# A change to a kernel

A Trainium2 kernel in Tile. Each change is traced through the code before it is run; then its result is given, and at the end why.

## The inputs

From the reference program:

~~~python
kernel_name = 'mk_adaln_ffn_d1_seqx_r4_1ecc4f'
~~~

The reference program's inputs, by name, type and shape:

~~~text
x: float32 [8, 256, 1024]
itok_B_2_6: int32 [8]
L0_cond_W_gate: float32 [2752, 1024]
L0_cond_W_up: float32 [2752, 1024]
L0_cond_W_down: float32 [1024, 2752]
L0_cond_A_gate: float32 [1, 16, 16, 1024]
L0_cond_B_gate: float32 [1, 16, 2752, 16]
L0_cond_A_up: float32 [1, 16, 16, 1024]
L0_cond_B_up: float32 [1, 16, 2752, 16]
L0_cond_A_down: float32 [1, 16, 16, 2752]
L0_cond_B_down: float32 [1, 16, 1024, 16]
L0_ffn_W_gate: float32 [1024, 8]
L0_ffn_b_gate: float32 [8]
L0_ffn_W_e: float32 [8, 1024, 1024]
L0_ffn_b_e: float32 [8, 1024]
~~~

## The kernel

This version passes the check below. Parts that the changes do not touch are left out, as marked.

~~~python
from contextlib import ExitStack
import concourse.bass as bass
import concourse.tile as tile
from concourse import mybir
from concourse.masks import make_identity
from concourse._compat import with_exitstack
F32 = mybir.dt.float32
I32 = mybir.dt.int32
BF16 = mybir.dt.bfloat16
F16 = mybir.dt.float16
AF = mybir.ActivationFunctionType
ALU = mybir.AluOpType
AX = mybir.AxisListType
P = 128
PSUM = bass.MemoryType.PSUM
B, S, H, F = 8, 256, 1024, 2752
R, RANK = 16, 16
E, TOP_K = 8, 2
T = B * S
KC = H // P
TH = T // 2
NB = 512
NTH = TH // P
FC = F // P
TAIL = FC
TW = F - FC * P
GROUPS = [[FC - 1, TAIL]] + [list(range(c, c + 4)) for c in range(0, FC - 1, 4)]
GW = [sum(TW if c == TAIL else P for c in g) for g in GROUPS]
C_OFF, C_MASK = 0, 2
C_TAIL = C_MASK + 2
C_TRI = C_TAIL + 4
C_IOTA = C_TRI + E * E
C_TOK = C_IOTA + P
C_BASE = C_TOK + T // P
C_END = C_BASE + E
C_THR = C_END + E
C_ROW = C_THR + T // P
C_SPARE = C_ROW + 1
NJ = 5
NPOS = E * NJ
C_ALL = C_SPARE + NPOS + 1
SPARE = (NJ + 1) * P
ROOM = NJ * P
NOV = max((TOP_K * T - k * ROOM) // P + k for k in range(TOP_K, TOP_K * T // ROOM + 1))
WB = KC // 2 * NB
FAR = 1 << 13
HALF = P // 2
@with_exitstack
def tile_lora_glu_then_moe(ctx: ExitStack, tc: tile.TileContext, a: dict, out: bass.AP):
    nc = tc.nc
    const = ctx.enter_context(tc.tile_pool(name="const", bufs=1))
    dramp = ctx.enter_context(tc.tile_pool(name="rows", bufs=1, space=bass.MemoryType.DRAM))
    xp = ctx.enter_context(tc.tile_pool(name="x", bufs=1))
    c0 = ctx.enter_context(ExitStack())
    wp = c0.enter_context(tc.tile_pool(name="w", bufs=2))
    up = c0.enter_context(tc.tile_pool(name="u", bufs=2))
    lp = c0.enter_context(tc.tile_pool(name="lora", bufs=1))
    lp2 = c0.enter_context(tc.tile_pool(name="lora2", bufs=1))
    actp = c0.enter_context(tc.tile_pool(name="act", bufs=2))
    condp = c0.enter_context(tc.tile_pool(name="cond", bufs=1))
    psp = ctx.enter_context(tc.tile_pool(name="ps", bufs=8, space=PSUM))
    def psum(name):
        return psp.tile([P, NB], F32, tag="ps", name=name)
    add, sub = ALU.add, ALU.subtract
    def vop(dst, x, y, op):
        nc.vector.tensor_tensor(dst, x, y, op)
    def pop(dst, x, y, op):
        nc.gpsimd.tensor_tensor(dst, x, y, op)
    xt = {}
    def load_x(h, eng, blocks):
        for kh, q in blocks:
            xt[h, kh, q] = xp.tile([P, KC // 2, NB], F32, tag=f"x{kh}{q}", name=f"x{h}_{kh}{q}")
            eng.dma_start(
                xt[h, kh, q].rearrange("p k t -> p (k t)"), a["xq"][h * 4 + kh * 2 + q]
            )
    def sums_x(h):
        t1, t2, t3 = (
            xp.tile([P, KC // 2, NB], F32, tag=f"xt{i}", name=f"xt{h}_{i}") for i in (1, 2, 3)
        )
        b11, b12, b21, b22 = (xt[h, kh, q] for kh, q in ((0, 0), (0, 1), (1, 0), (1, 1)))
        vop(t1, b12, b11, sub)
        vop(t2, b22, t1, sub)
        vop(t3, b22, b12, sub)
        xt[h, "ops"] = (b11, b21, b22, t1, t2, t3)
        return b12, b21, t2
    def last_sum_x(h, s):
        b12, b21, t2 = s
        vop(b12, b21, t2, sub)
        xt[h, "ops"] += (b12,)
    gu_w, d_w = {}, {}
    def sums_w(kind, raw, n, name):
        a11, a12, a22, a21 = (raw[:, i, :n] for i in range(4))
        s2, s3, s4 = (
            wp.tile([P, 2 * P if kind == "d" else NB], F32, tag=f"{kind}s{i}", name=f"{name}_s{i}", bufs=1)[:, :n]
            for i in (2, 3, 4)
        )
        pop(s3, a11, a21, sub)
        pop(a21, a21, a22, add)
        pop(s2, a21, a11, sub)
        pop(s4, a12, s2, sub)
        return a11, a12, a22, a21, s2, s3, s4
    def load_gu(h, c):
        raw = wp.tile([P, 4, NB], F32, tag="gu", name=f"wgu{h}_{c}")
        if c == TAIL:
            nc.sync.dma_start(
                raw.rearrange("p i n -> p (i n)")[:, : KC * P], a["W_tail"]
            )
            gu_w[h, c] = raw
            return
        nc.sync.dma_start(raw.rearrange("p i n -> p (i n)"), a["W_gu"][c])
        gu_w[h, c] = sums_w("gu", raw, NB, f"wgu{h}_{c}")
    def load_d(h, g, i):
        n = len(GROUPS[g]) // 2 * P
        raw = wp.tile([P, 4, 2 * P], F32, tag="d", name=f"wd{h}_{g}_{i}")
        nc.sync.dma_start(
            raw.rearrange("p i n -> p (i n)")[:, : 4 * n], a[f"W_d{g}"][i]
        )
        raw = raw.rearrange("p i n -> p (i n)")[:, : 4 * n].rearrange("p (i n) -> p i n", n=n)
        d_w[h, g, i] = sums_w("d", raw, n, f"wd{h}_{g}_{i}")
    idx = const.tile([P, 2], I32, name="idx")
    nc.scalar.dma_start(idx, a["idx"])
    ctab = const.tile([P, C_ALL], F32, name="ctab")
# ... lines 123 to 126 left out
    utri = const.tile([P, P], BF16, name="utri")
    nc.scalar.dma_start(utri, a["utri"])
    comb = const.tile([P, P], F32, name="comb")
    nc.scalar.dma_start(comb, a["comb"])
    wgate = const.tile([P, KC * E + 32 - E], F32, name="wgate")
    nc.scalar.dma_start(wgate, a["W_router"])
    bgate = const.tile([P, E], F32, name="bgate")
    nc.scalar.dma_start(bgate, a["b_router"].partition_broadcast(P))
    ident = const.tile([P, P], F32, name="ident")
    make_identity(nc, ident)
    ones = const.tile([P, P], BF16, name="ones")
    nc.vector.memset(ones, 1.0)
    cond_rows = dramp.tile([T, H], F32, name="cond_rows")
    idf = const.tile([P, 2], F32, name="idf")
    wrap = const.tile([P, 2], F32, name="wrap")
# ... lines 142 to 145 left out
    rowf = const.tile([P, 2, 2], F32, name="rowf")
    rowi = const.tile([P, 2, 2], I32, name="rowi")
# ... lines 148 to 153 left out
    def gather(dst, table, row):
        return nc.gpsimd.indirect_dma_start(
            out=dst,
            out_offset=None,
            in_=table,
            in_offset=bass.IndirectOffsetOnAxis(ap=row, axis=0),
        )
    def masked(dst, src):
        nc.vector.tensor_tensor(
            dst.rearrange("p (b s) -> p b s", s=S),
            src.rearrange("p (b s) -> p b s", s=S),
            ctab[:, C_MASK : C_MASK + 2].unsqueeze(2).to_broadcast([P, 2, S]),
            ALU.mult,
        )
    lora = {}
    def load_lora_gu(h):
        lora[h, "raw"] = lp.tile([P, H], F32, tag="raw", name=f"raw_gu{h}")
        gather(lora[h, "raw"], a["A_gu"], rows["gu", h])
    def load_lora_d(h):
        lora[h, "bd"] = lp2.tile([P, H], F32, tag="bd", name=f"bd{h}")
        gather(lora[h, "bd"], a["B_d"], rows["d", h])
    def load_lora_group(h, g):
        w = GW[g]
        t = lp.tile([P, NB], F32, tag="bgu", name=f"bgu{h}_{g}", bufs=2)[:, :w]
        gather(t, a[f"B_gu{g}"], rows["gu", h])
        lora[h, "bgu", g] = t
        t = lp.tile([P, NB], F32, tag="ad", name=f"ad{h}_{g}")[:, :w]
        gather(t, a[f"A_d{g}"], rows["d", h])
        lora[h, "ad", g] = t
    def lora_aT(h):
        raw = lora[h, "raw"]
        aT = lora[h, "aT"] = lp.tile([P, KC, P], F32, tag="aT", name=f"aT{h}")
        for k0 in range(0, KC, 4):
            ps = psum(f"ps_aT{h}_{k0}")
            for k in range(4):
                nc.tensor.transpose(
                    ps[:, k * P : (k + 1) * P], raw[:, (k0 + k) * P : (k0 + k + 1) * P], ident
                )
            nc.scalar.copy(aT[:, k0 : k0 + 4, :].rearrange("p k r -> p (k r)"), ps)
    def lora_t(h):
# ... lines 194 to 205 left out
        lora[h, "t"] = lp.tile([P, NB], F32, tag="t", name=f"t{h}")
        masked(lora[h, "t"], ps)
    def lora_rows(banks, w, t):
        for q in range(4):
            strip = slice(32 * q, 32 * q + 32)
            nc.tensor.matmul(
                banks[q],
                w[q][strip, :],
                t[strip, :],
                start=False,
                stop=True,
                skip_group_check=True,
            )
    def products(name, A, X, n, between=None):
        def prod(label, ai, xi, bank=None, stop=True):
            ps = psum(f"ps_{name}{label}") if bank is None else bank
            for j in range(n):
                nc.tensor.matmul(
                    ps,
                    A(ai, j),
                    X(xi, j),
                    start=(j == 0 and bank is None),
                    stop=(j == n - 1 and stop),
                    skip_group_check=True,
                )
            return ps
        p1 = prod("1", 0, 0, stop=False)
        u2 = up.tile([P, NB], F32, tag="u2", name=f"u2_{name}")
        nc.scalar.copy(u2, p1)
        p5 = prod("5", 3, 3, stop=False)
        if between is not None:
            between()
        p6 = prod("6", 4, 4)
        vop(u2, p6, u2, add)
        p7 = prod("7", 5, 5)
        u3 = up.tile([P, NB], F32, tag="u3", name=f"u3_{name}")
        vop(u3, p7, u2, add)
        vop(u2, p5, u2, add)
        prod("2", 1, 1, bank=p1, stop=False)
        p4 = prod("4", 2, 6, stop=False)
        p3 = prod("3", 6, 2, stop=False)
        return p1, p3, p4, p5, u3, u2
    acts = {}
    def act_tile(h, c, q):
        acts[h, c, q] = actp.tile([P, NB], F32, tag=f"a{q}", name=f"a{h}_{c}_{q}", bufs=6)
        return acts[h, c, q]
    def gate(sg, g):
        nc.scalar.activation(sg, g, AF.Sigmoid)
        vop(sg, g, sg, ALU.mult)
    def gate_up(h, g, c, between=None):
        bgu = lora[h, "bgu", g]
        at = GROUPS[g].index(c) * P
        t = lora[h, "t"] if (h, "t") in lora else None
        if c == TAIL:
            return gate_up_tail(h, g, bgu[:, at : at + TW])
        A, X = gu_w.pop((h, c)), xt[h, "ops"]
        X = lambda i, j: xt[h, "ops"][i][:, j, :]
        p1, p3, p4, p5, u3, u4 = products(
            f"gu{h}_{c}", lambda i, j: A[i][:, j * P : (j + 1) * P], X, KC // 2, between
        )
        lora_rows((p1, p3, p4, p5), [bgu[:, at : at + P]] * 4, lora[h, "t"])
        for q, (lo, hi) in enumerate((((None, p1), (p4, u3)), ((p3, u4), (p5, u3)))):
            sg = up.tile([P, NB], F32, tag=f"sg{q}", name=f"sg{h}_{c}_{q}")
            if q == 0:
                gate(sg, p1)
                c21 = up.tile([P, NB], F32, tag="c21", name=f"c21_{h}_{c}", bufs=1)
                vop(c21, p4, u3, add)
                vop(act_tile(h, c, q), c21, sg, ALU.mult)
            else:
                vop(u4, p3, u4, add)
                vop(u3, p5, u3, add)
                gate(sg, u4)
                vop(act_tile(h, c, q), u3, sg, ALU.mult)
    def gate_up_tail(h, g, bgu):
        w = gu_w.pop((h, TAIL)).rearrange("p i n -> p (i n)")
        for q in range(2):
            b = lp2.tile([P, 2, TW], F32, tag="btail", name=f"btail{h}_{q}")
            for m in range(2):
                col = C_TAIL + 2 * m + q
                nc.vector.tensor_scalar(b[:, m, :], bgu, ctab[:, col : col + 1], None, ALU.mult)
            ps = psum(f"ps_tail{h}_{q}")
            for k in range(KC):
# ... lines 288 to 297 left out
            sg = up.tile([P, NB], F32, tag=f"sg{q}", name=f"sgt{h}_{q}")
            gate(sg[:TW], ps[:TW])
            u = up.tile([P, NB], F32, tag="u3", name=f"ut{h}_{q}")
            nc.scalar.copy(u[:TW], ps[TW:])
            t = act_tile(h, TAIL, q)
            nc.gpsimd.memset(t[TW:], 0.0)
            vop(t[:TW], u[:TW], sg[:TW], ALU.mult)
    sums_a = {}
    def act_sums(h, g, j):
        n = len(GROUPS[g]) // 2
        ca, cb = GROUPS[g][j], GROUPS[g][j + n]
        b11, b12, b21, b22 = acts[h, ca, 0], acts[h, ca, 1], acts[h, cb, 0], acts[h, cb, 1]
        t1, t2, t3, t4 = (
            actp.tile([P, NB], F32, tag=f"at{i}", name=f"at{h}_{g}_{j}_{i}") for i in range(4)
        )
        vop(t1, b12, b11, sub)
        vop(t2, b22, t1, sub)
        vop(t3, b22, b12, sub)
        vop(t4, b21, t2, sub)
        sums_a[h, g, j] = (b11, b21, b22, t1, t2, t3, t4)
    def lora_adT(h, g):
        raw, chunks = lora[h, "ad", g], GROUPS[g]
        aT = lora[h, "adT", g] = lp2.tile([P, 4, 64], F32, tag="adT", name=f"adT{h}_{g}")
        ps = psum(f"ps_adT{h}_{g}").rearrange("p (j r) -> p j r", r=P)
        full = len(chunks) - (chunks[-1] == TAIL)
        for j, c in enumerate(chunks):
            w = TW if c == TAIL else P
            nc.tensor.transpose(ps[:w, j, :], raw[:, j * P : j * P + w], ident)
        nc.scalar.copy(aT[:, :full, :], ps[:, :full, :64])
        if full < len(chunks):
            nc.gpsimd.memset(aT[TW:, full, :], 0.0)
            nc.scalar.copy(aT[:TW, full, :], ps[:TW, full, :64])
    def lora_td(h, g):
# ... lines 331 to 343 left out
        if g == 0:
            lora[h, "td"] = lp.tile([P, NB], F32, tag="td", name=f"td{h}")
            nc.vector.tensor_copy(lora[h, "td"], ps)
        else:
            vop(lora[h, "td"], ps, lora[h, "td"], add)
    def lora_td_all(h):
        ps = psum(f"ps_tds{h}")
        nc.tensor.matmul(ps, comb, lora[h, "td"], start=True, stop=True)
        masked(lora[h, "td"], ps)
    cond = {}
    def down(h, g, i, between=None):
        n, last = len(GROUPS[g]) // 2, g == len(GROUPS) - 1
        A = d_w.pop((h, g, i))
        p1, p3, p4, p5, u3, u4 = products(
            f"d{h}_{g}_{i}",
            lambda ai, j: A[ai][:, j * P : (j + 1) * P],
            lambda xi, j: sums_a[h, g, j][xi],
            n,
            between,
        )
        if g == 0:
            for o in range(2):
                for q in range(2):
                    cond[h, 2 * i + o, q] = condp.tile(
                        [P, NB], F32, tag=f"cond{2 * i + o}_{q}", name=f"cond{h}_{2 * i + o}_{q}"
                    )
        d11, d12, d21, d22 = (cond[h, 2 * i + o, q] for o in range(2) for q in range(2))
        if last:
            bd, td = lora[h, "bd"], lora[h, "td"]
            lo, hi = (bd[:, (2 * i + o) * P : (2 * i + o + 1) * P] for o in range(2))
            lora_rows((p1, p3, p4, p5), (lo, lo, hi, hi), td)
        if g == 0:
            nc.scalar.copy(d11, p1)
            vop(d12, p3, u4, add)
            vop(d21, p4, u3, add)
            vop(d22, p5, u3, add)
            return
        vop(d11, p1, d11, add)
        for d, u in ((d12, u4), (d21, u3), (d22, u3)):
            pop(d, d, u, add)
        for d, ps in ((d12, p3), (d21, p4), (d22, p5)):
            vop(d, ps, d, add)
    sel = const.tile([P, 2, NTH, E], BF16, name="sel")
    def router_part(h, i):
        ps = psum(f"ps_route{h}_{i}")
        for q in range(4):
            c = 2 * i + q // 2
            nc.tensor.matmul(
                ps[32 * q : 32 * q + 32, :], wgate[:, c * E : c * E + 32], cond[h, c, q % 2], start=True, stop=True
            )
        if i == 0:
            lora[h, "lgT"] = up.tile([P, NB], F32, tag="c21", name=f"lgT{h}", bufs=1)
            nc.vector.tensor_copy(lora[h, "lgT"], ps)
        else:
            vop(lora[h, "lgT"], ps, lora[h, "lgT"], add)
    def router(h):
        ps = psum(f"ps_logit{h}")
        for c in range(4):
            nc.tensor.transpose(
                ps[:, c * P : (c + 1) * P], lora[h, "lgT"][:, c * P : (c + 1) * P], ident
            )
        parts = ps.rearrange("p (c m q e) -> p q c m e", m=2, q=2, e=32)
        lg = const.tile([P, 2, 4, E], F32, tag="lg", name=f"lg{h}")
        nc.vector.tensor_tensor(
            lg,
            parts[:, :, :, 0, :E],
            bgate.unsqueeze(1).unsqueeze(1).to_broadcast([P, 2, 4, E]),
            add,
        )
        nc.vector.tensor_tensor(lg, parts[:, :, :, 1, :E], lg, add)
        lg = lg.rearrange("p q c e -> p (q c) e")
        full = [P, NTH, E, E]
        own = lg.unsqueeze(3).to_broadcast(full)
        other = lg.unsqueeze(2).to_broadcast(full)
        beats, ties = (
            up.tile([P, NB], F32, tag=tag, name=f"{tag}cmp{h}").rearrange(
                "p (t e j) -> p t e j", e=E, j=E
            )
            for tag in ("u2", "u3")
        )
        tri = ctab[:, C_TRI:C_IOTA].rearrange("p (e j) -> p e j", j=E)
        nc.vector.tensor_tensor(beats, other, own, ALU.is_gt)
        nc.vector.tensor_tensor(ties, other, own, ALU.is_equal)
        nc.vector.tensor_tensor(ties, ties, tri.unsqueeze(1).to_broadcast(full), ALU.mult)
        nc.vector.tensor_tensor(beats, beats, ties, ALU.add)
        rank = const.tile([P, NTH, E], F32, tag="rank", name=f"rank{h}")
        nc.vector.tensor_reduce(rank, beats, AX.X, ALU.add)
        nc.vector.tensor_scalar(sel[:, h], rank, float(TOP_K), 1.0, ALU.is_lt, ALU.mult)
    cnt = const.tile([P, 2, E], F32, name="cnt")
    base1 = const.tile([P, E], F32, name="base1")
    NK = TOP_K * NTH
    def behind(ins, others):
        for o in others:
            tc.add_manual_dep(
                ins.ins,
                o.ins.name,
                mybir.DependencyInfo(mybir.DependencyClass.NoSync, mybir.DependencyReason.DATA),
                reason="this goes first",
            )
    def small(shape, name, dt=F32, tag=None):
        return const.tile(shape, dt, tag=tag or name, name=name)
    def lower_higher(pos):
        slot = small([P, TOP_K, NTH], "slot")
        both = small([P, NTH], "both")
        nc.vector.tensor_reduce(slot[:, 1, :], pos, AX.X, ALU.max)
        nc.vector.tensor_reduce(both, pos, AX.X, ALU.add)
        vop(slot[:, 0, :], both, slot[:, 1, :], sub)
        return slot.rearrange("p k t -> p (k t)")
    def tokens(h, slot, n, tile_tags, lanes, pool=up):
        def onehot(tag, name):
            return pool.tile([P, 2 * NB], F16, tag=tag, name=name, bufs=2)
        tilei = small([P, NK], "tilei", I32)
        tilef = small([P, NK], "tilef")
        lane = small([P, NK], "lane")
        nc.vector.tensor_copy(tilei, slot)
        nc.vector.tensor_scalar(tilei, tilei, 7, None, ALU.arith_shift_right)
        nc.vector.tensor_copy(tilef, tilei)
        nc.vector.scalar_tensor_tensor(lane, tilef, -float(P), slot, ALU.mult, add)
        tile1, tok1 = (
            onehot(tag, f"{nm}{h}_{n}")[:, : NK * n].rearrange("p (k t) -> p k t", t=n)
            for nm, tag in zip(("tile1", "tok1"), tile_tags)
        )
        iota = ctab[:, C_IOTA : C_IOTA + P]
        nc.vector.tensor_tensor(
            tile1,
            tilef.unsqueeze(2).to_broadcast([P, NK, n]),
            iota[:, :n].unsqueeze(1).to_broadcast([P, NK, n]),
            ALU.is_equal,
        )
        number = ctab[:, C_TOK + h * NTH : C_TOK + (h + 1) * NTH]
        pop(
            tok1.rearrange("p (k t) n -> p k t n", k=TOP_K),
            tile1.rearrange("p (k t) n -> p k t n", k=TOP_K),
            number.unsqueeze(1).unsqueeze(3).to_broadcast([P, TOP_K, NTH, n]),
            ALU.mult,
        )
        lane1 = {}
        for c in range(0, NK, 8):
            lane1[c] = onehot(lanes[c // 8], f"lane{h}_{n}_{c}").rearrange(
                "p (k t) -> p k t", t=P
            )
            nc.vector.tensor_tensor(
                lane1[c],
                lane[:, c : c + 8].unsqueeze(2).to_broadcast([P, 8, P]),
                iota.unsqueeze(1).to_broadcast([P, 8, P]),
                ALU.is_equal,
            )
        def product(first=()):
            bank = psum(f"ps_token{h}_{n}")[:, :n]
            for k in range(NK):
                ins = nc.tensor.matmul(
                    bank,
                    lane1[k // 8 * 8][:, k % 8, :],
                    tok1[:, k, :],
                    start=(k == 0),
                    stop=(k == NK - 1),
                )
                if k == 0:
                    behind(ins, first)
            return bank, ins
        return product
    token0 = const.tile([P, NPOS], F32, name="token0")
    gidx = const.tile([P, NPOS], I32, name="gidx")
    sidx = const.tile([P, NPOS], I32, name="sidx")
    parts = const.tile([P, 4], I32, name="parts")
    gidx0, sidx0, gidx1, sidx1 = (parts[:, i : i + 1] for i in range(4))
    cnti = const.tile([P, E + 1], I32, name="cnti")
    def indices(g, s, token, spare):
        n = token.shape[-1]
        nc.vector.tensor_scalar(g, token, -1.0, 0.0, add, ALU.max)
        empty = small([P, NPOS], "empty")[:, :n]
        nc.vector.scalar_tensor_tensor(empty, token, 1.0, spare, ALU.is_lt, ALU.mult)
        return nc.vector.scalar_tensor_tensor(s, token, -1.0, empty, add, add)
    def places(h, first=()):
        s2 = sel[:, h].rearrange("p t e -> p (t e)")
        ps = psum(f"ps_place{h}")[:, : NTH * E]
        ins = nc.tensor.matmul(ps, utri, s2, start=True, stop=False, skip_group_check=True)
        behind(ins, first)
        for d in range(1, NTH):
            nc.tensor.matmul(
# ... lines 524 to 529 left out
            )
        slots = small([P, NTH, E], "lg")
        base = base1 if h else ctab[:, C_BASE : C_BASE + E]
        vop(
            slots,
# ... lines 535 to 539 left out
    def route(h, first=(), middle=()):
        slots = places(h, first)
        pc = psum(f"ps_count{h}")[:, :E]
        for t in range(NTH):
            last = nc.tensor.matmul(pc, ones, sel[:, h, t, :], start=(t == 0), stop=(t == NTH - 1))
        for part in middle:
            last = part([last])
        full = [P, NTH, E]
        end = ctab[:, C_END : C_END + E]
        pos = small(full, "rank")
        vop(pos, slots, end.unsqueeze(1).to_broadcast(full), ALU.is_ge)
        nc.vector.scalar_tensor_tensor(pos, pos, float(FAR), slots, ALU.mult, add)
        vop(pos, pos, sel[:, h], ALU.mult)
        slot = lower_higher(pos)
        spare = ctab[:, C_SPARE : C_SPARE + NPOS + 1]
        if h == 0:
            vop(base1, pc, ctab[:, C_BASE : C_BASE + E], add)
            nc.vector.tensor_copy(cnt[:, 0], pc)
            nc.vector.tensor_scalar(
                cnti[:, E:], cnt[:, 0, :1], float(P), 1.0, ALU.is_lt, ALU.mult
            )
            product = tokens(h, slot, NPOS, ("sg0", "sg1"), ("sg0", "sg1"))
            def rest():
                nc.vector.tensor_copy(token0, product()[0])
                indices(gidx0, sidx0, token0[:, :1], spare[:, :1])
            return rest
        bank, last = tokens(h, slot, NPOS, ("u3", "u3"), ("u2", "u2"))([last])
        token = small([P, NPOS], "token")
        vop(token, bank, token0, add)
        ins = indices(gidx, sidx, token, spare[:, :NPOS])
        ins2 = nc.vector.tensor_tensor(cnt[:, 1], pc, cnt[:, 0], add)
        behind(ins2, [ins])
        nc.vector.tensor_copy(cnti[:, :E], cnt[:, 1])
        second = small([P, 1], "second")
        behind(nc.vector.tensor_copy(second, bank[:, :1]), [ins2])
        indices(gidx1, sidx1, second, spare[:, NPOS:])
        return last
    def rows_part(h, i, first=()):
        for t in range(0, NTH, 2):
            ps = psum(f"ps_row{h}_{i}_{t}")
            for u in range(2):
                for o in range(2):
                    ins = nc.tensor.transpose(
                        ps[:, (2 * u + o) * P : (2 * u + o + 1) * P],
                        cond[h, 2 * i + o, t // 4][:, (t % 4 + u) * P : (t % 4 + u + 1) * P],
                        ident,
                    )
                    if t + u + o == 0:
                        behind(ins, first)
            tag = f"{'a' if h else 'sg'}{t // 2 % 2}"
            bufs = 6 if h else 2
            row = (actp if h else up).tile(
                [P, 2, 2 * P], F32, tag=tag, name=f"row{h}_{i}_{t}", bufs=bufs
            )
            nc.scalar.copy(row.rearrange("p u c -> p (u c)"), ps)
            t0 = h * TH + t * P
            nc.sync.dma_start(
                cond_rows[t0 : t0 + 2 * P, 2 * i * P : (2 * i + 2) * P].rearrange(
                    "(u p) c -> p u c", p=P
                ),
                row,
            )
        return ins
    W, WS, bias = {}, {}, {}
    W[0] = None
    def load_e(e):
        m = e % 2
        if m == 0 and W[0] is None:
            W[0] = {
                (kh, nh): xp.tile([P, WB], F32, tag=f"x{kh}{nh}", name=f"we_{kh}{nh}")
# ... lines 610 to 612 left out
            WS[0] = [xp.tile([P, WB], F32, tag=f"xt{i}", name=f"ws_{i}") for i in (1, 2, 3)]
# ... lines 614 to 616 left out
        ]
    def sums_e(e, which, first=()):
        b11, b12, b21, b22 = (W[e % 2][kh, nh] for kh in range(2) for nh in range(2))
        t = WS[e % 2]
        for i in which:
            x, y = ((b12, b11), (b22, t[0]), (b22, b12), (b21, t[1]))[i]
            behind(nc.vector.tensor_tensor(t[i], x, y, sub), first)
    lo, hi = slice(0, HALF), slice(HALF, P)
    adds, earlier = [], []
    issued = []
    def indirect(dst, src, col):
        return nc.gpsimd.indirect_dma_start(
            out=dst,
            out_offset=None,
            in_=src,
            in_offset=bass.IndirectOffsetOnAxis(ap=col, axis=0),
        )
    def relu(dst, src):
        nc.scalar.activation(dst, src, AF.Relu, scale=1.0 / TOP_K)
    def rows_transposed(g, gT, st, i):
        for k0 in range(0, KC, 4):
            ps = psum(f"ps_g{i}_{k0}")
            for k in range(4):
                nc.tensor.transpose(
                    ps[:, k * P : (k + 1) * P], g[:, (k0 + k) * P : (k0 + k + 1) * P], ident
                )
            nc.scalar.copy(gT[:, k0 : k0 + 4, :].rearrange("p k t -> p (k t)"), ps)
        if st is None:
            return gT
        a11, a12, a21, a22 = (
            gT[:, kh * 4 : kh * 4 + 4, rows] for rows in (lo, hi) for kh in range(2)
        )
        s1, s2, s3, s4 = (st[:, i] for i in range(4))
        vop(s1, a21, a22, add)
        vop(s2, s1, a11, sub)
        vop(s3, a11, a21, sub)
        issued.append(nc.vector.tensor_tensor(s4, a12, s2, sub))
        return a11, a12, a22, s1, s2, s3, s4
    def strassen(i, A, blocks, t, b1, b0, new, first=()):
        a11, a12, a22, s1, s2, s3, s4 = A
        b11, b12, b21, b22 = (blocks[kh, nh] for kh in range(2) for nh in range(2))
        t1, t2, t3, t4 = t
        px, py, pz, pw = (psum(f"ps_{n}{i}") for n in "xyzw")
        one = [(px[lo], a11, b11, k, k == 0, True) for k in range(4)]
        one += [(py[lo], s4, b22, k, k == 0, k == 3) for k in range(4)]
        one += [(pz[lo], s3, t3, k, k == 0, k == 1) for k in (0, 1)]
        one += [(px[lo], a12, b21, k, False, k == 3) for k in range(4)]
        two = [(py[hi], s1, t1, k, k == 0, k == 3) for k in range(4)]
        two += [(pz[hi], s2, t2, k, k == 0, k == 3) for k in range(4)]
        two += [(pw[hi], s3, t3, k, k == 2, k == 3) for k in (2, 3)]
        two += [(px[hi], a22, t4, k, k == 0, k == 3) for k in range(4)]
        u, v, y = new("u"), new("v"), new("y")
        for n, pair in enumerate(zip(one, two)):
            for dst, w, x, k, start, stop in pair:
                ins = nc.tensor.matmul(
                    dst,
                    w[:, k, :],
                    x[:, k * NB : (k + 1) * NB],
                    start=start,
                    stop=stop,
                    skip_group_check=True,
                )
                if n == 0:
                    behind(ins, first)
            if n == 3:
                vop(u[lo], px[lo], b1[lo], add)
        vop(u[lo], pz[hi], u[lo], add)
        vop(v[lo], py[hi], u[lo], add)
        vop(u[lo], pz[lo], u[lo], add)
        vop(v[hi], pw[hi], u[lo], add)
        z1 = new("z1")
        vop(z1, py, v, add)
        relu(y[:, NB:], z1)
        z0 = new("z0")
        vop(z0, px, b0, add)
        vop(z0[hi], z0[hi], v[hi], add)
        relu(y[:, :NB], z0)
        return y
    def sum_bias(dst, b, first=()):
        b0, b1 = b[:, :NB], b[:, NB:]
        behind(nc.vector.tensor_copy(dst[lo], b0[lo]), first)
        behind(nc.vector.tensor_tensor(dst[hi], b0[hi], b1[hi], sub), first)
    def add_rows(y, n, col):
        added = nc.gpsimd.indirect_dma_start(
            out=out,
            out_offset=bass.IndirectOffsetOnAxis(ap=col[:n], axis=0),
            in_=y[:n],
            in_offset=None,
            compute_op=ALU.add,
        )
        for w in earlier:
            tc.add_manual_dep(
                added.ins,
                w.ins.name,
                mybir.DependencyInfo(mybir.DependencyClass.Sync, mybir.DependencyReason.DATA),
                reason="the output's rows",
            )
        for w in adds:
            tc.declare_no_dep(added.ins, w.ins, reason="other tokens of the same expert")
        behind(added, issued)
        return added
    pre = {}
    def pre_loads():
        rows = wp.tile([P, 4, NB], F32, tag="gu", name="pre_rows").rearrange("p i n -> p (i n)")
        pre["g"], pre["gT"] = rows[:, :H], rows[:, H:].rearrange("p (k t) -> p k t", t=P)
        pre["b"] = lp.tile([P, H], F32, tag="raw", name="pre_b")
        indirect(pre["g"], cond_rows[:TH, :], gidx0)
        nc.scalar.dma_start(pre["b"], a["b_e"][:1, :].partition_broadcast(P))
    def pre_sums():
        pre["b0"] = up.tile([P, NB], F32, tag="sg0", name="pre_b0")
        sum_bias(pre["b0"], pre["b"])
    def pre_rows():
        t4 = wp.tile([P, 4, NB], F32, tag="gu", name="pre_t4").rearrange("p i n -> p (i n)")
        WS[0].append(t4)
        sums_e(0, (3,))
        st = lp.tile([P, 4, KC // 2, HALF], F32, tag="aT", name="pre_s")
        pre["A"] = rows_transposed(pre["g"], pre["gT"], st, "pre")
        issued.clear()
    def pre_tile(first):
        tags = {"u": ("bgu", 2), "v": ("bgu", 2), "z1": ("ad", 1), "z0": ("t", 1)}
        def new(kind):
            if kind == "y":
                return pre["g"]
            tag, bufs = tags[kind]
            return lp.tile([P, NB], F32, tag=tag, name=f"pre_{kind}", bufs=bufs)
        y = strassen("pre", pre["A"], W[0], WS[0], pre["b"][:, NB:], pre["b0"], new, first)
        return add_rows(y, P, sidx0)
    load_lora_gu(0)
    NG, NI = len(GROUPS), KC // 2
    x_sums = {}
    for h in range(2):
        done = set()
        def group_loads(g):
            if g < NG and (h, "bgu", g) not in lora:
                load_lora_group(h, g)
        def one_gate_up(g, c, between=None):
            if c in done or c == TAIL:
                return
            done.add(c)
            if (h, c) not in gu_w:
                load_gu(h, c)
            gate_up(h, g, c, between)
        def begin():
            if h == 0:
                lora_aT(h)
            lora_t(h)
            load_gu(h, TAIL)
            gate_up_tail(h, 0, lora[h, "bgu", 0][:, P : P + TW])
            last_sum_x(h, x_sums[h])
            if h == 1:
                finish(0)
        def finish(h):
            router_part(h, NI - 1)
            router(h)
            rows_part(h, NI - 1)
        for g, chunks in enumerate(GROUPS):
            group_loads(g)
# ... lines 774 to 786 left out
            for j in range(len(chunks) // 2):
                act_sums(h, g, j)
            last = g == NG - 1
            if h == 0 and g == 1:
                earlier[:] = [
                    tc.keep_in_program_order(nc.gpsimd.dma_start(o, x))
                    for o, x in ((out[:T, :], a["x"]), (out[T:, :], a["x"][:SPARE, :]))
                ]
                load_lora_gu(1)
            if h == 0 and last:
                load_x(1, nc.gpsimd, ((0, 0), (0, 1), (1, 1), (1, 0)))
            for i in range(NI):
                load_d(h, g, i)
                def between():
                    if i == 0:
                        lora_td_all(h)
                    else:
                        router_part(h, i - 1)
                        if h == 0:
                            rows_part(h, i - 1)
                down(h, g, i, between if last else None)
                if h == 1 and g == 1:
                    if i == 0:
                        tokens0 = route(0)
                    elif i == 2:
                        tokens0()
                if h == 1 and last:
                    if i == 0:
                        load_e(0)
                        pre_loads()
                        sums_e(0, (0,))
                        pre_sums()
                    elif i == 1:
                        sums_e(0, (2, 1))
                    elif i == 2:
                        pre_rows()
                if h == 0 and last and i == 1:
                    lora_aT(1)
                    x_sums[1] = sums_x(1)
                if h == 0 and last and i == 2:
                    load_gu(1, GROUPS[0][0])
            if h == 0 and last:
                load_lora_d(1)
    router_part(1, NI - 1)
    router(1)
    last = rows_part(1, 0, [rows_part(1, NI - 1)])
    last = route(1, [last], [lambda first, i=i: rows_part(1, i, first) for i in (1, 2)])
    adds.append(pre_tile([last]))
    c0.close()
    wep = ctx.enter_context(tc.tile_pool(name="we", bufs=1))
    gp = ctx.enter_context(tc.tile_pool(name="gathered", bufs=3))
    pools = (gp, wep)
    braw = [pools[m].tile([P, H], F32, name=f"b{m}", bufs=1) for m in range(2)]
    bsum = [pools[m].tile([P, NB], F32, name=f"bsum{m}", bufs=1) for m in range(2)]
    W[1] = {
        (kh, nh): wep.tile([P, WB], F32, name=f"we1_{kh}{nh}") for nh in range(2) for kh in range(2)
    }
    WS[0][3] = gp.tile([P, WB], F32, name="ws_4", bufs=1)
    WS[1] = [wep.tile([P, WB], F32, name=f"ws1_{i}") for i in range(4)]
    def load_bias(e):
        nc.sync.dma_start(braw[e % 2], a["b_e"][e : e + 1, :].partition_broadcast(P))
    gathered = {}
    def load_rows(i, col):
        gathered[i] = gp.tile([P, H], F32, tag="g", name=f"g{i}")
        issued.append(indirect(gathered[i], cond_rows, col))
    def transposed(i, sums=True):
        gT = gp.tile([P, KC, P], F32, tag="gT", name=f"gT{i}")
        st = None
        if sums:
            st = gp.tile([P, 4, KC // 2, HALF], F32, tag="s", name=f"s{i}", bufs=3)
        return gT, rows_transposed(gathered.pop(i), gT, st, i)
    def out_tile(name):
        return gp.tile([P, H], F32, tag="y", name=f"y{name}", bufs=2)
    def whole(i, A, m):
        def new(kind):
            if kind == "y":
                return out_tile(i)
            return gp.tile([P, NB], F32, tag=kind[0], name=f"{kind}_{i}", bufs=2)
        return strassen(i, A, W[m], WS[m], braw[m][:, NB:], bsum[m], new)
    def plain(i, gT, m, parts):
        n, cols = P // parts, H // max(parts, 2)
        y = out_tile(f"{i}_{parts}")
        for half in range(2 if parts == 1 else 1):
            strips = [(half, slice(0, P))] if parts == 1 else [
                (j, slice(j * n, (j + 1) * n)) for j in range(parts)
            ]
            ps = psum(f"ps_e{i}_{parts}_{half}")
            for k in range(KC):
                for j, lanes in strips:
                    nh, c = divmod(j * cols, NB)
                    c += k % 4 * NB
                    nc.tensor.matmul(
                        ps[lanes, :cols],
                        gT[:, k, :n],
                        W[m][k // 4, nh][:, c : c + cols],
                        start=(k == 0),
                        stop=(k == KC - 1),
                    )
            z = gp.tile([P, NB], F32, tag="z", name=f"z{i}_{parts}_{half}", bufs=2)
            for j, lanes in strips:
                at = j * cols
                vop(z[lanes, :cols], ps[lanes, :cols], braw[m][lanes, at : at + cols], add)
                relu(y[:n, at : at + cols], z[lanes, :cols])
        return y
    def value(table, i):
        return nc.values_load(
            table[:1, i : i + 1], skip_runtime_bounds_check_because="worked out on VectorE"
        )
    def empty_tile(i, col):
        y = out_tile(f"{i}_none")
        nc.vector.memset(y[: HALF // 2], 0.0)
        return add_rows(y, HALF // 2, col)
    def one_tile(i, n, at, gT, A):
        m, col = i // NJ % 2, columns(i)[1]
        done = []
        with tc.If(n > at + HALF) as full:
            done.append(add_rows(whole(i, A, m), P, col))
        if at < 0:
            with full.Else():
                done.append(empty_tile(i, col))
            return done
        with full.Else():
            with tc.If(n > at + HALF // 2) as half:
                done.append(add_rows(plain(i, gT, m, 2), HALF, col))
            with half.Else():
                with tc.If(n > at) as some:
                    done.append(add_rows(plain(i, gT, m, 4), HALF // 2, col))
                with some.Else():
                    done.append(empty_tile(i, col))
        return done
    def columns(i):
        if i == NJ - 1:
            return gidx1, sidx1
        c = i + 1 if i < NJ else i
        return gidx[:, c : c + 1], sidx[:, c : c + 1]
    AHEAD = 4
    for i in range(3):
        load_rows(i, columns(i)[0])
    load_bias(0)
    first = list(issued)
    sums_e(0, (3,), first)
    ready = {i: transposed(i) for i in range(2)}
    sum_bias(bsum[0], braw[0], issued)
    for e in range(E):
        n = value(cnti, e)
        for j in range(NJ):
            i = e * NJ + j
            if i == 0:
                load_rows(3, columns(3)[0])
            if i + AHEAD < NPOS:
                load_rows(i + AHEAD, columns(i + AHEAD)[0])
            if i == NJ - 1:
                tile_done = one_tile(i, value(cnti, E), -HALF, *ready.pop(i))
            else:
                tile_done = one_tile(i, n, (j + (e == 0)) * P, *ready.pop(i))
            adds += tile_done
            issued.clear()
            if e + 1 < E:
                if j == 0:
                    for ins in load_e(e + 1):
                        if e == 0:
                            for row in first:
                                tc.add_manual_dep(
# ... lines 950 to 953 left out
                                    ),
                                    reason="rows first",
                                )
                    load_bias(e + 1)
                else:
                    sums_e(e + 1, ((), (0, 2), (1, 3), (), ())[j], tile_done)
            for k in ((i + 2,), (i + 2,), (i + 2, i + 3), (), (i + 2,))[j]:
                if k < NPOS:
                    ready[k] = transposed(k)
            if e + 1 < E and j == 3:
                sum_bias(bsum[(e + 1) % 2], braw[(e + 1) % 2], tile_done)
        earlier[:] = adds
        adds.clear()
    NTT = T // P
    op = ctx.enter_context(tc.tile_pool(name="over", bufs=1))
    def osmall(shape, name, dt=F32):
        return op.tile(shape, dt, tag=name, name=name)
    over = osmall([P, E, NTT], "over")
    ins = nc.vector.tensor_tensor(
        over,
        cnt[:, 1].unsqueeze(2).to_broadcast([P, E, NTT]),
        ctab[:, C_THR : C_THR + NTT].unsqueeze(1).to_broadcast([P, E, NTT]),
        ALU.is_gt,
    )
    behind(ins, earlier)
    ntile = osmall([P, E], "ntile")
    nc.vector.tensor_reduce(ntile, over, AX.X, add)
    novf = osmall([P, 1], "novf")
    nc.vector.tensor_reduce(novf, ntile, AX.X, add)
    nov = const.tile([P, 1], I32, name="nov")
    nc.vector.tensor_copy(nov, novf)
    nover = value(nov, 0)
    with tc.If(nover > 0):
        before = osmall([P, E, E], "before")
# ... lines 988 to 1000 left out
        )
        token = osmall([P, NPOS], "token")[:, :NOV]
        for h in range(2):
            full = [P, NTH, E]
# ... lines 1005 to 1011 left out
            nc.vector.scalar_tensor_tensor(pos, pos, float(FAR), sel[:, h], add, ALU.mult)
            bank = tokens(h, lower_higher(pos), NOV, ("u", "u"), ("v", "v"), gp)()[0]
            if h == 0:
                nc.vector.tensor_copy(token, bank)
            else:
                vop(token, bank, token, add)
        ogidx, osidx, owidx = (osmall([P, NOV], n, I32) for n in ("ogidx", "osidx", "owidx"))
        spare = ctab[:, C_SPARE + NPOS : C_SPARE + NPOS + 1]
        indices(ogidx, osidx, token, spare.to_broadcast([P, NOV]))
        past = osmall([P, NOV, E - 1], "past")
        nc.vector.tensor_tensor(
# ... lines 1023 to 1032 left out
        with ExitStack() as nested:
            for t in range(NOV):
                if t:
                    nested.enter_context(tc.If(nover > t))
                col = owidx[:, t : t + 1]
                for (kh, nh), dst in W[0].items():
                    indirect(dst, a[f"W_e{kh}{nh}"], col)
                indirect(braw[0], a["b_e128"], col)
                load_rows(NPOS + t, ogidx[:, t : t + 1])
                y = plain(NPOS + t, transposed(NPOS + t, False)[0], 0, 1)
                earlier[:] = [add_rows(y, P, osidx[:, t : t + 1])]
                issued.clear()
def kernel(
# ... lines 1046 to 1049 left out
):
# ... lines 1051 to 1053 left out
    def rows_of_A(m):
        return np.asarray(m)[0].reshape(R * RANK, -1)
    def rows_of_B(m):
        return np.asarray(m)[0].transpose(0, 2, 1).reshape(R * RANK, -1)
# ... lines 1058 to 1061 left out
    ctab[:, C_OFF + 1] = p % RANK
    ctab[:, C_MASK : C_MASK + 2] = 0.5 * ((p // RANK)[:, None] % 2 == np.arange(2))
    ctab[:, C_TAIL : C_TAIL + 4] = strip[:, None] == np.arange(4)
    ctab[:, C_TRI:C_IOTA] = (np.arange(E)[None, :] < np.arange(E)[:, None]).reshape(-1)
    ctab[:, C_IOTA:C_TOK] = p
    ctab[:, C_TOK:C_BASE] = (np.arange(T) + 1).reshape(-1, P).T
# ... lines 1068 to 1070 left out
    ctab[:, C_ROW] = p
    region = np.append(np.arange(NPOS) % NJ, NJ)
    ctab[:, C_SPARE:] = T + 1 + p[:, None] + region * P
    batch = (strip % 2) * 2 + (p // RANK) % 2
    batch = np.stack([batch, batch + 4], axis=1)
    def blocks(m, rows, cols):
        m = m[rows]
        return m.reshape(-1, P, m.shape[1])[:, :, cols].transpose(1, 0, 2).reshape(P, -1)
# ... lines 1079 to 1087 left out
    router = np.zeros((P, KC * E + 32 - E), np.float32)
    router[:, : KC * E] = blocks(np.asarray(L0_ffn_W_gate), slice(0, H), slice(0, E))
    K0, K1 = slice(0, H // 2), slice(H // 2, H)
    ins = {
# ... lines 1092 to 1094 left out
        "xq": np.stack(
            [
                blocks(xT, k, slice(t0, t0 + NB))
                for h in range(2)
                for k in (K0, K1)
# ... lines 1100 to 1104 left out
        "W_gu": np.stack(
            [
                np.concatenate(
                    [
                        blocks(w, k, slice(c * P, (c + 1) * P))
                        for w, k in ((WgT, K0), (WgT, K1), (WuT, K1), (WuT, K0))
                    ],
# ... lines 1112 to 1115 left out
        ),
        "W_tail": blocks(
            np.concatenate([WgT[:, FC * P :], WuT[:, FC * P :]], axis=1), slice(0, H), slice(0, P)
        ),
        "W_router": router,
        "b_router": np.asarray(L0_ffn_b_gate),
        "comb": (p[:, None] % 64 == p[None, :] % 64).astype(np.float32),
        "utri": (p[:, None] < p[None, :]).astype(mybir.dt.np(BF16)),
    }
    w = np.asarray(L0_ffn_W_e).reshape(E, 2, KC // 2, P, 2, NB).transpose(1, 4, 0, 3, 2, 5)
# ... lines 1126 to 1130 left out
    for g, chunks in enumerate(GROUPS):
# ... lines 1132 to 1139 left out
        ins[f"W_d{g}"] = np.stack(
            [
                np.concatenate(
                    [
                        blocks(WdT, f, slice((2 * i + o) * P, (2 * i + o + 1) * P))
                        for o, f in ((0, fa), (0, fb), (1, fb), (1, fa))
                    ],
# ... lines 1147 to 1153 left out
    for name, v in ins.items():
        v = np.ascontiguousarray(v)
        arrays[f"in_{name}"] = v
        aps[name] = nc.dram_tensor(
            f"in_{name}", v.shape, mybir.dt.from_np(v.dtype), kind="ExternalInput"
        ).ap()
    out = nc.dram_tensor("out", (T + SPARE, H), F32, kind="ExternalOutput").ap()
# ... lines 1161 to 1165 left out
~~~

## The check

Each version is built for the chip and then run in the instruction-level simulator with its race detector on. The run must end, and the outputs must be finite and agree with the reference within bounds. A version can fail by a data race, a semaphore race, a deadlock, NaN or inf, wrong values, a read of memory that it has not written, or a refusal by the build. The simulator fills memory that was never written with NaN and refuses most reads of bytes that still belong to an earlier tile. Tile gives a tile its slot at its first write; tiles of one tag take their slots in the order in which the code first writes them, while other ready work may be reordered; a deadlock over slots is found when the kernel is built.

## Change 1, to the kernel above

~~~diff
--- before.py
+++ after.py
@@ -563,17 +563,20 @@
                 nc.vector.tensor_copy(token0, product()[0])
                 indices(gidx0, sidx0, token0[:, :1], spare[:, :1])
             return rest
-        bank, last = tokens(h, slot, NPOS, ("u3", "u3"), ("u2", "u2"))([last])
-        token = small([P, NPOS], "token")
-        vop(token, bank, token0, add)
-        ins = indices(gidx, sidx, token, spare[:, :NPOS])
-        ins2 = nc.vector.tensor_tensor(cnt[:, 1], pc, cnt[:, 0], add)
-        behind(ins2, [ins])
-        nc.vector.tensor_copy(cnti[:, :E], cnt[:, 1])
-        second = small([P, 1], "second")
-        behind(nc.vector.tensor_copy(second, bank[:, :1]), [ins2])
-        indices(gidx1, sidx1, second, spare[:, NPOS:])
-        return last
+        product = tokens(h, slot, NPOS, ("u3", "u3"), ("u2", "u2"))
+        def rest(first):
+            bank, last = product(first)
+            token = small([P, NPOS], "token")
+            vop(token, bank, token0, add)
+            ins = indices(gidx, sidx, token, spare[:, :NPOS])
+            ins2 = nc.vector.tensor_tensor(cnt[:, 1], pc, cnt[:, 0], add)
+            behind(ins2, [ins])
+            nc.vector.tensor_copy(cnti[:, :E], cnt[:, 1])
+            second = small([P, 1], "second")
+            behind(nc.vector.tensor_copy(second, bank[:, :1]), [ins2])
+            indices(gidx1, sidx1, second, spare[:, NPOS:])
+            return last
+        return last, rest
     def rows_part(h, i, first=()):
         for t in range(0, NTH, 2):
             ps = psum(f"ps_row{h}_{i}_{t}")
@@ -652,7 +655,7 @@
         vop(s3, a11, a21, sub)
         issued.append(nc.vector.tensor_tensor(s4, a12, s2, sub))
         return a11, a12, a22, s1, s2, s3, s4
-    def strassen(i, A, blocks, t, b1, b0, new, first=()):
+    def strassen(i, A, blocks, t, b1, b0, new, first=(), between=None):
         a11, a12, a22, s1, s2, s3, s4 = A
         b11, b12, b21, b22 = (blocks[kh, nh] for kh in range(2) for nh in range(2))
         t1, t2, t3, t4 = t
@@ -676,8 +679,10 @@
                     stop=stop,
                     skip_group_check=True,
                 )
-                if n == 0:
+                if n in (0, 8):
                     behind(ins, first)
+            if n == 7 and between is not None:
+                first = [between([ins])]
             if n == 3:
                 vop(u[lo], px[lo], b1[lo], add)
         vop(u[lo], pz[hi], u[lo], add)
@@ -704,6 +709,8 @@
             in_offset=None,
             compute_op=ALU.add,
         )
+        return ordered(added)
+    def ordered(added):
         for w in earlier:
             tc.add_manual_dep(
                 added.ins,
@@ -732,14 +739,16 @@
         st = lp.tile([P, 4, KC // 2, HALF], F32, tag="aT", name="pre_s")
         pre["A"] = rows_transposed(pre["g"], pre["gT"], st, "pre")
         issued.clear()
-    def pre_tile(first):
+    def pre_tile(first, between):
         tags = {"u": ("bgu", 2), "v": ("bgu", 2), "z1": ("ad", 1), "z0": ("t", 1)}
         def new(kind):
             if kind == "y":
                 return pre["g"]
             tag, bufs = tags[kind]
             return lp.tile([P, NB], F32, tag=tag, name=f"pre_{kind}", bufs=bufs)
-        y = strassen("pre", pre["A"], W[0], WS[0], pre["b"][:, NB:], pre["b0"], new, first)
+        y = strassen(
+            "pre", pre["A"], W[0], WS[0], pre["b"][:, NB:], pre["b0"], new, first, between
+        )
         return add_rows(y, P, sidx0)
     load_lora_gu(0)
     NG, NI = len(GROUPS), KC // 2
@@ -830,8 +839,8 @@
     router_part(1, NI - 1)
     router(1)
     last = rows_part(1, 0, [rows_part(1, NI - 1)])
-    last = route(1, [last], [lambda first, i=i: rows_part(1, i, first) for i in (1, 2)])
-    adds.append(pre_tile([last]))
+    last, rest = route(1, [last], [lambda first, i=i: rows_part(1, i, first) for i in (1, 2)])
+    adds.append(pre_tile([last], rest))
     c0.close()
     wep = ctx.enter_context(tc.tile_pool(name="we", bufs=1))
     gp = ctx.enter_context(tc.tile_pool(name="gathered", bufs=3))
@@ -892,10 +901,9 @@
         return nc.values_load(
             table[:1, i : i + 1], skip_runtime_bounds_check_because="worked out on VectorE"
         )
-    def empty_tile(i, col):
-        y = out_tile(f"{i}_none")
-        nc.vector.memset(y[: HALF // 2], 0.0)
-        return add_rows(y, HALF // 2, col)
+    def empty_tile(i):
+        at = T + i % NJ * P
+        return ordered(nc.gpsimd.dma_start(out[at : at + P, :P], ident))
     def one_tile(i, n, at, gT, A):
         m, col = i // NJ % 2, columns(i)[1]
         done = []
@@ -903,7 +911,7 @@
             done.append(add_rows(whole(i, A, m), P, col))
         if at < 0:
             with full.Else():
-                done.append(empty_tile(i, col))
+                done.append(empty_tile(i))
             return done
         with full.Else():
             with tc.If(n > at + HALF // 2) as half:
@@ -912,7 +920,7 @@
                 with tc.If(n > at) as some:
                     done.append(add_rows(plain(i, gT, m, 4), HALF // 2, col))
                 with some.Else():
-                    done.append(empty_tile(i, col))
+                    done.append(empty_tile(i))
         return done
     def columns(i):
         if i == NJ - 1:
~~~

### Trace

1. The hunks, in order.
 - `route(1)`: the one-hot tiles are still built in place, but the token product and all writes of `gidx`, `sidx`, `cnt[:, 1]`, `cnti[:, :E]`, `gidx1` and `sidx1` move into `rest(first)`. `(last, rest)` is returned.
 - `strassen`: new `between`, called after pair 7. Pair 8 gets `behind(ins, first)`. Touches PE order and the `ps` banks.
 - `add_rows`: its ordering tail becomes `ordered(added)`.
 - `pre_tile`: passes `between` on.
 - Call site: unpacks the pair and hands `rest` to `pre_tile`.
 - `empty_tile(i)`: the memset and accumulating scatter through `col` become a plain gpsimd DMA of `ident` to `out[T + i % NJ * P : +P, :P]`. Both callers are altered.

2. Banks for the moved product. Does the `ps` tag, with 8 slots, run out? `pc` is written in `route(1)` and read only by `cnt[:, 1]`, now inside `rest`. First writes in strassen: `px` and `py` at n=0, `pz` at n=4 through `two[4]`, then the token bank, then `pw` at n=8 through `two[8]`. With `pc` that makes 6 live banks. Between `pc` and `px` come two `rows_part` calls of 4 banks each, and each of those is freed by its `nc.scalar.copy`, which waits on nothing of `rest`. The old code likewise held `pc` across those 8 tiles. Six fit in eight.

3. Is there a cycle on PE? Pair 7's last matmul precedes token matmul 0, and token matmul 15 (NK = 2·8 = 16) precedes both matmuls of pair 8. The token operands are `lane1` and `tok1`, made from `slot`, which comes from `sel` and `places`; none depends on strassen. DVE reads of the token bank feed `token` and `second`, neither of which waits for a later pair. The edges run one way.

4. Accumulation flags. The token bank opens with `start=(k == 0)` in its own bank and two live tiles never share one, so it clears no bits of `px`, `py` or `pz`. Per the Trainium skill on PSUM, a first-matmul flag clears only the containing bank over the quadrants written. At the interruption, pairs 0–3 have done `px[lo]` k=0..3 with a11, and pairs 10–13 continue it with start False. Those bits survive.

5. SBUF tags. `u3` holds tile1 and tok1 and `u2` both lanes, each with two slots, all written before strassen. Strassen's `new` takes `bgu`, `ad` and `t` from `lp`; `pre["b0"]` holds `sg0`. Nothing in strassen asks for `u2` or `u3`, so holding them longer blocks no one. `token`, `empty` and `second` are first written in the same order as before.

6. Moved writes against their readers. `add_rows(y, P, sidx0)` uses `sidx0`, written by `route(0)`'s rest. `load_rows(0..2)`, `value(cnti, e)` and `columns(i)` all come after `pre_tile` returns, hence after `rest` in code order. No name is read ahead of its write. For `whole`, `between` is None and `first` is `()`, so pair 8 gains no edge.

7. `empty_tile` legality. `ident` is [128, 128] F32 and the destination is 128 rows by 128 columns. The largest end is T + 4·128 + 128 = T + 640, and `out` has T + 768 rows. A plain SBUF to DRAM copy issued from gpsimd is fine, and `dma_start` results already serve as `w.ins` in `earlier`.

8. Which rows do other scatters of the same expert touch? `ordered` still runs `tc.declare_no_dep(added.ins, w.ins, ...)` for each w in `adds`, so disjoint rows must make this safe. An empty lane has token 0, so `indices` gives s = -1 + spare = T + p + region·P. `region` is `np.arange(NPOS) % NJ`, then NJ in the last column.

9. Experts 1 to 7: `columns(i)` returns column i, region i % 5, and `empty_tile(i)` writes region i % 5. A tile runs only one branch, so the five tiles of one expert keep to different rows. Earlier experts are in `earlier`, with Sync edges. This part holds.

10. Expert 0: `columns` uses `c = i + 1 if i < NJ`. The pre tile uses `sidx0`, region 0. Tile 0 uses column 1, region 1; tile 1 region 2; tile 2 region 3; tile 3 column 4, region 4; tile 4 uses `sidx1` from `spare[:, NPOS:]`, region 5. But `empty_tile(i)` writes region i: tile 0 to 0, tile 3 to 3, tile 4 to 4. That is the region of the preceding tile. The old call used `col` and so followed the shifted table.

11. Does a run meet it? Tiles 0 to 3 cover slots from `(j + 1) * P`. Take n = 480: tile 2 has at = 384, n - at = 96 > 64, so it adds 128 lanes, of which 32 are empty and go to T + 384 + 96 .. T + 511. Tile 3 has at = 512, not below n, so `empty_tile(3)` writes T + 384 .. T + 511, columns 0–127: the same bytes. Take n = 560: tile 3 has 48 lanes and adds 64, so lanes 48–63 land in region 4; with `cnti[E]` = 0, tile 4 runs `empty_tile(4)` on region 4. Only a count that fills the added lanes exactly, or one of 640 or more with a full last tile, escapes. The mean count is 4096/8 = 512; the actual count is not printed.

12. Does anything else order the pair? Both are issued from gpsimd, but the Trainium skill on DMA says two DMAs through one queue are not ordered, and that an accumulating DMA beside another access of its bytes needs a wait on the earlier semaphore. The removed memset also took a `y` slot, whose wait covered only the add two tiles back, and it is now gone. `behind(added, issued)` is NoSync. `load_rows` between the tiles waits on `g` buffers, not on the previous add. The printed code shows no join of DMAs at the end of an If.

13. Forecast: the moved product closes on all counts. The new plain write overlaps the previous expert-0 tile's accumulate in the spare rows, with the dependency explicitly removed. The values there are spare, so wrong values are less likely than a reported race. It depends on expert 0's count and on the detector following indirect rows, which keeps a pass possible.

Verdict before the run: it fails with a data race (chance of passing: 36 in 100).

### Result

The version failed with a data race.

~~~text
RaceCondition: Single-core race (core 0)
WRITE(out) without proper synchronization with prior op WRITE(out) that updates DMASW5_49 to 96, but this WRITE only waited on DMASW5_49 >= 80. Both are SDMA packets (numbered per (queue, engine) ring, over the whole run, in the order their producers registered them): prior is packet #45 on SWDGE queue 0 (qPoolDynamic) engine 12; current is packets on SWDGE queue 0 (qPoolDynamic) engines 0,1,2,3,4,5,6,7,8,9,10,11,12,13,14,15 (#48 on engine 0): same ring (engine 12), but no packet from #45 up to (not including) #48 carries DMB or WB, and a bit on the later packet itself orders nothing before it [cut]
Prior Instruction I-6665 :  PL DMACopy wait:S[Activation_49]>=264 out=[dt.float32@out_set:[[1024, 2816], [1, 1024]]] in=[dt.float32@y2_6622_set:[[1024, 128], [1, 1024]], dt.int32@sidx_137_set+3:[[40, 128], [1, 1]], R[Pool_last_index_6663]] queue=qPoolDynamic mode=Copy oob_is_err=True cce_op=AluOpType.add single_packet=False ant_dge_precooked=False  update:S[DMASW5_49]+=16
Current Instruction I-6908 :  PL DMACopy wait:S[DMASW0_49]>=96 out=[dt.float32@out_set+2490368:[[1024, 128], [1, 128]]] in=[dt.float32@ident_113_set:[[128, 128], [1, 128]]] queue=qPoolDynamic mode=Copy oob_is_err=True cce_op=AluOpType.bypass single_packet=False ant_dge_precooked=False  update:S[DMASW0_49]+=16
~~~

## Trying a fix

Step 10 found it. The prior op reads `y2` and `sidx+3`: tile 2, region 3. The current op writes `ident` at out+2490368, row 2432 = T + 3·128: `empty_tile(3)`. Expert 0 must use the region its `columns(i)` names, one higher, for tile 4 too.

~~~diff
--- before.py
+++ after.py
@@ -903,5 +903,5 @@
         )
     def empty_tile(i):
-        at = T + i % NJ * P
+        at = T + (i % NJ + (i < NJ)) * P
         return ordered(nc.gpsimd.dma_start(out[at : at + P, :P], ident))
     def one_tile(i, n, at, gT, A):
~~~

Expert 0's tiles 0 to 4 now write regions 1 to 5, those of `sidx` columns 1 to 4 and `sidx1`, and the pre tile keeps region 0. Tile 4 ends at T + 768, the last row of `out`. Experts 1 to 7 are unchanged. The edit adds no tile or edge. What remains is a detector that does not resolve indirect rows, or a second fault hidden behind this race; the single prior packet on engine 12 speaks for resolved rows. Chance of passing: 85 in 100.

The patched version passed the check.

The pass confirms that the race on expert 0's spare rows is gone; the patched version was not run on a chip. The patch cures the fault, gives up no part of the change and leaves the edges alone. Tile 4's rows were not in the message, so the pass does not prove that half separately. In the forecast, "T + 768, the last row of `out`" is false: that is the exclusive end, and the last row is T + 767.

## Why change 1 failed

The deciding rule, from the code, is that the exemption by `declare_no_dep` needs disjoint rows where nothing else orders the two writes. Before the change `empty_tile(i, col)` kept them so by scattering through the tile's own column. On a chip the race is real, as the Trainium skill on DMA says accumulating DMAs need a wait and one queue does not order them; whether these spare rows reach a result is not printed.

The trace in hindsight. The forecast was right. Steps 10 and 11 decided it, and the result settles step 13's doubt whether the detector sees the overlap. Step 11 is false in "Only a count that fills the added lanes exactly, or one of 640 or more": 560 with `cnti[E]` = 1 also escapes, since tile 3 uses region 4 and tile 4 takes the full branch in region 5 (not run). Step 12 does not show its "covered only the add two tiles back": before the change positions 0 to 3 called `out_tile` four times each, in different arms, and which slot `3_none` took is not printed. Step 9 is inexact in "Earlier experts are in `earlier`": `earlier[:] = adds` keeps only the writes of the expert just finished. Expert 0's count was an estimate, resting on inputs not printed.

To carry over. When a write that took its rows from a shifted index table is given a computed address, recompute the table's shift for each group that it treats specially, and check that the rows stay disjoint from those of every write exempted by `declare_no_dep`, unless something else orders the two.
